# A change to a kernel

A Trainium2 kernel in raw Bass. Each change is traced through the code before it is run; then its result is given, and at the end why.

## The inputs

From the reference program:

~~~python
kernel_name = 'mk_sandwich_d4_jaxref_r8_0198a7'
~~~

The reference program's inputs, by name, type and shape:

~~~text
L0_attn_x: float32 [8, 256, 128]
L0_attn_w_q: float32 [128, 1024]
L0_attn_w_k: float32 [128, 1024]
L0_attn_w_v: float32 [128, 2048]
L0_attn_w_a: float32 [128, 16]
L0_attn_w_b: float32 [128, 16]
L0_attn_w_g: float32 [128, 2048]
L0_attn_w_out: float32 [2048, 128]
L0_attn_A_log: float32 [16]
L0_attn_dt_bias: float32 [16]
L0_attn_conv_q: float32 [1024, 4]
L0_attn_conv_k: float32 [1024, 4]
L0_attn_conv_v: float32 [2048, 4]
L0_attn_norm_w: float32 [128]
L0_ffn_wqkv: float32 [2, 128, 1536]
L0_ffn_q_scale: float32 [2, 64]
L0_ffn_k_scale: float32 [2, 64]
L0_ffn_wo: float32 [2, 512, 128]
L0_ffn_ln_g: float32 [2, 128]
L0_ffn_ln_b: float32 [2, 128]
L0_ffn_w1: float32 [2, 128, 682]
L0_ffn_b1: float32 [2, 682]
L0_ffn_w2: float32 [2, 341, 128]
L0_ffn_b2: float32 [2, 128]
L1_attn_W1_q: float32 [64, 256]
L1_attn_W2_q: float32 [64, 256]
L1_attn_W1_k: float32 [64, 128]
L1_attn_W2_k: float32 [64, 128]
L1_attn_Wv: float32 [128, 128]
L1_attn_bv: float32 [128]
L1_attn_Wo: float32 [128, 128]
L1_attn_bo: float32 [128]
L1_ffn_w1_w: float32 [512, 128]
L1_ffn_w1_s: float32 [512]
L1_ffn_w2_w: float32 [512, 128]
L1_ffn_w2_s: float32 [512]
L1_ffn_h1_w: float32 [512, 512]
L1_ffn_h1_s: float32 [512]
L1_ffn_h2_w: float32 [512, 512]
L1_ffn_h2_s: float32 [512]
L1_ffn_w3_w: float32 [128, 512]
L1_ffn_w3_s: float32 [128]
L2_attn_Wq: float32 [128, 1024]
L2_attn_Wk: float32 [128, 1024]
L2_attn_Wv: float32 [128, 1024]
L2_attn_Wo: float32 [1024, 128]
L2_ffn_gate_W: float32 [128, 8]
L2_ffn_gate_b: float32 [8]
L2_ffn_expert_W: float32 [8, 128, 128]
L2_ffn_expert_b: float32 [8, 128]
L3_attn_ln1_w: float32 [128]
L3_attn_ln1_b: float32 [128]
L3_attn_ln2_w: float32 [128]
L3_attn_ln2_b: float32 [128]
L3_attn_m1_W_in: float32 [512, 128]
L3_attn_m1_conv_w: float32 [256, 4]
L3_attn_m1_conv_b: float32 [256]
L3_attn_m1_W_xp: float32 [136, 256]
L3_attn_m1_W_dt: float32 [256, 8]
L3_attn_m1_dt_b: float32 [256]
L3_attn_m1_A_log: float32 [256, 64]
L3_attn_m1_D: float32 [256]
L3_attn_m1_W_out: float32 [128, 256]
L3_attn_m2_W_in: float32 [512, 128]
L3_attn_m2_conv_w: float32 [256, 4]
L3_attn_m2_conv_b: float32 [256]
L3_attn_m2_W_xp: float32 [136, 256]
L3_attn_m2_W_dt: float32 [256, 8]
L3_attn_m2_dt_b: float32 [256]
L3_attn_m2_A_log: float32 [256, 64]
L3_attn_m2_D: float32 [256]
L3_attn_m2_W_out: float32 [128, 256]
L3_ffn_w_gate: int32 [384, 128]
L3_ffn_w_up: int32 [384, 128]
L3_ffn_w_down: int32 [128, 384]
~~~

## The kernel

This version passes the check below. Parts that the changes do not touch are left out, as marked.

~~~python
from contextlib import ExitStack
import concourse.bass as bass
from concourse import mybir
F32 = mybir.dt.float32
BF16 = mybir.dt.bfloat16
I32 = mybir.dt.int32
ALU = mybir.AluOpType
ACT = mybir.ActivationFunctionType
AXX = mybir.AxisListType.X
P = 128
B, T, D = 8, 256, 128
NT = B * T // P
TPB = T // P
# ... lines 14 to 18 left out
        sb = lambda name, shape, dt=F32: ctx.enter_context(nc.sbuf_tensor(name, shape, dt))
        self.banks = ctx.enter_context(nc.psum_tensor("banks", [P, 8, 512], F32))
        self.bank = [self.banks[:, i, :] for i in range(8)]
        self.X = sb("residual", [P, NT, D])
        self.Y = sb("block_out", [P, NT, D])
        self.HT = sb("norm_featmajor", [P, B, PAD + T])
        self.H = sb("norm", [P, NT, D])
        self.ident = sb("ident", [P, P])
# ... lines 27 to 33 left out
    def sb(self, name, shape, dt=F32):
        return self.ctx.enter_context(self.nc.sbuf_tensor(f"{name}_{self.id}", shape, dt))
# ... lines 36 to 48 left out
def across(ap, n):
    return ap.unsqueeze(1).to_broadcast([ap.shape[0], n, *ap.shape[1:]])
# ... lines 51 to 72 left out
def layer_norm_steps(nc, dve, src, stats, mv, rstd, var_ready, rstd_ready, r, apply):
    HALF = NT // 2
    for half in range(2):
# ... lines 76 to 82 left out
        cols = slice(half * HALF, (half + 1) * HALF)
# ... lines 84 to 88 left out
def normalise(k, add_y=False, make_ht=True, src=None, affine=None, norm=True, meanwhile=None):
# ... lines 90 to 92 left out
    with Part(k) as p:
# ... lines 94 to 97 left out
        H = k.H
# ... lines 99 to 102 left out
        with nc.Block() as block:
# ... lines 104 to 108 left out
            def _(pool):
                nc.gpsimd.memset(half[:], -0.5)
                pool.drain()
                for n in range(2 * rounds):
                    cols = slice(n % 2 * NT // 2, (n % 2 + 1) * NT // 2)
# ... lines 114 to 179 left out
        normalise(k, add_y, meanwhile=weights)
# ... lines 181 to 249 left out
        normalise(k, add_y, meanwhile=weights)
# ... lines 251 to 289 left out
def lay_out_experts(i, d, np):
    E = 8
# ... lines 292 to 297 left out
def ffn_experts(k, add_y):
# ... lines 299 to 301 left out
    with Part(k) as p:
# ... lines 303 to 305 left out
        S, M, W, V = (p.sb(n, [P, NT, E]) for n in ("score", "mask", "weight", "tmp"))
# ... lines 307 to 309 left out
        AT = p.sb("weighted_act", [P, 2, E, D])
# ... lines 311 to 330 left out
        normalise(k, add_y, meanwhile=weights)
# ... lines 332 to 489 left out
def flash_attn(k, add_y):
# ... lines 491 to 493 left out
    HG = 4
    NP = H // HG
    with Part(k) as p:
# ... lines 497 to 502 left out
        S = p.sb("probs", [P, 2, 2, HG, T])
        SW = p.sb("weighted", [P, 2, HG, T])
        PT = p.sb("weighted_keymajor", [P, 2, HG * TPB, P])
        OT = p.sb("heads_out_featmajor", [P, 2, CB, T])
# ... lines 507 to 541 left out
        normalise(k, add_y, meanwhile=weights)
        with nc.Block() as block:
            @block.tensor
            def _(pe):
                pe.wait_ge(loaded, 96)
                def project(b, slot, n, i, o):
                    if i == 0:
                        pe.wait_ge(xb_ready, b + 1)
                    if n < 8:
                        for h in range(2):
                            c = n % 4 * 2 + h
                            mm = nc.tensor.matmul(o[:, h * T:(h + 1) * T], w["qk"[n // 4]][:, c * P:(c + 1) * P], xb[:, slot],
                                                  start=True, stop=True)
                    else:
                        t, h = (n - 8) // 2, (n - 8) % 2
                        mm = nc.tensor.matmul(o, xb[:, slot, t * P:(t + 1) * P], w["v"][:, h * 512:(h + 1) * 512],
# ... lines 558 to 563 left out
                def score(b, slot, j, u):
# ... lines 565 to 568 left out
                    for h in range(HG):
                        c, r = (j * HG + h) // 2, h % 2 * DK
                        mm = nc.tensor.matmul(k.bank[2 * u + h % 2][:, h // 2 * T:(h // 2 + 1) * T],
# ... lines 572 to 574 left out
                def turn(b, slot, j, u):
# ... lines 576 to 579 left out
                    for h in range(HG):
                        for kt in range(TPB):
                            at = h * TPB + kt
                            mm = nc.tensor.transpose(k.bank[4 + at // 4][:, at % 4 * P:(at % 4 + 1) * P],
                                                     SW[:, u, h, kt * P:(kt + 1) * P], k.ident[:])
                    mm.then_inc(turned, 1)
                def last_projection(slot, parts):
                    for n in parts:
                        t, c = n // CB, n % CB
                        mm = nc.tensor.matmul(k.bank[6][:, 256 + t * D:256 + (t + 1) * D], OT[:, slot, c, t * P:(t + 1) * P],
                                              wo[:, c, :], start=c == 0, stop=c == CB - 1)
                    return mm
                def values(b, slot, j, u):
# ... lines 593 to 596 left out
                    for h in range(HG):
                        hd = j * HG + h
                        at = h % 2 * 2 + h // 2
                        for kt in range(TPB):
                            mm = nc.tensor.matmul(k.bank[6][h % 2 * DK:(h % 2 + 1) * DK, h // 2 * P:(h // 2 + 1) * P],
                                                  v2[:, slot, kt, hd * DK:(hd + 1) * DK], PT[:, u, at * TPB + kt, :],
                                                  start=kt == 0, stop=kt == TPB - 1)
                    if u == 1 and j % 2 == 0 and not (isinstance(b, int) and b == 0):
                        mm = last_projection(1 - slot, range(4 * j, 4 * j + 8))
# ... lines 606 to 659 left out
                def out(b, slot, j, u):
                    act.wait_ge(heads, (b * NP + j) * 2 + u + 1)
                    if j == 2 and u == 1 and not (isinstance(b, int) and b == 0):
                        out_block(b - 1)
                    nc.scalar.activation(OT[:, slot, 2 * j:2 * j + 2, u * P:(u + 1) * P],
                                         k.bank[6][:, 0:2 * P].rearrange("p (c t) -> p c t", t=P), ACT.Copy).then_inc(heads_out, 1)
# ... lines 666 to 773 left out
def plucker_attn(k, add_y):
# ... lines 775 to 779 left out
    with Part(k) as p:
# ... lines 781 to 785 left out
        HALF, STEP = H // 2, P + DH
# ... lines 787 to 794 left out
        E = p.sb("probs", [P, 2, 4, T + P])
        rsum = p.sb("rsum", [P // 2, 2, T])
        OT = p.sb("heads_out_featmajor", [P, T])
# ... lines 798 to 801 left out
        ot_ready, final, done = (p.sem(n) for n in ("ot_ready", "final", "done"))
# ... lines 803 to 810 left out
        normalise(k, add_y, meanwhile=weights)
        with nc.Block() as block:
            @block.tensor
            def _(pe):
                pe.wait_ge(loaded, 80)
                def out_of(pe, b, g):
# ... lines 817 to 822 left out
                    for r in range(4):
                        h = 4 * g + r
                        first, last = h % HALF == 0, h % HALF == HALF - 1
# ... lines 826 to 909 left out
            def _(dve):
# ... lines 911 to 946 left out
                def spread(b):
                    if not (isinstance(b, int) and b == 0):
                        dve.wait_ge(heads, b * G)
                    for t in range(TPB):
                        for a in range(2):
                            cols = slice(a * P // 2, (a + 1) * P // 2)
# ... lines 953 to 1068 left out
def window_attention_layer(k, l, add_y):
    nc, H, DK, HALF = k.nc, 8, 64, 32
    CB, HG, NU, W0, W1 = H * DK // P, 4, 2, P, 192
    with Part(k) as p:
# ... lines 1073 to 1082 left out
        S = p.sb("scores", [P, 2, HG, W0 + W1])
        E = p.sb("probs", [P, 2, HG, W0 + T])
# ... lines 1085 to 1088 left out
        OT = p.sb("heads_out_featmajor", [P, CB, T])
# ... lines 1090 to 1119 left out
        with nc.Block() as block:
            @block.tensor
            def _(pe):
# ... lines 1123 to 1181 left out
                def turn_out(b, u):
                    pe.wait_ge(q["heads_out"], b * NU + u + 1)
                    for n in range(2 * TPB):
                        c, t = 2 * u + n // TPB, n % TPB
                        i = nc.tensor.transpose(k.bank[7][:, n * P:(n + 1) * P], O[:, t, c * P:(c + 1) * P], k.ident[:])
                    i.then_inc(q["o_turned"], 1)
# ... lines 1188 to 1218 left out
            def _(act):
                def move_v(b):
                    act.wait_ge(q["read_out"], b * TPB + TPB)
                    after(act, "heads", b * NU)
                    nc.scalar.activation(v[:], raw[:, :, 2, :], ACT.Copy).then_inc(q["v_moved"], 1)
                def read_out(b, t):
# ... lines 1225 to 1228 left out
                    nc.scalar.activation(raw[:, t], k.banks[:, 4:7, :], ACT.Copy).then_inc(q["read_out"], 1)
                def copy_turned(b, n):
                    act.wait_ge(q["turned"], b * 4 + n + 1)
                    nc.scalar.activation(qkT[:, n // 2, :, 0:P], k.bank[n].rearrange("p (c t) -> p c t", c=CB),
                                         ACT.Copy).then_inc(q["t_act"], 1)
# ... lines 1234 to 1242 left out
                def copy_probs(b, u):
                    for n in (0, 1):
                        act.wait_ge(q["p_turned"], (b * NU + u) * 3 + n + 1)
                        nc.scalar.activation(ET[:, u, 4 * n:4 * n + 4, :], k.bank[TB + n].rearrange("p (a t) -> p a t", t=P),
                                             ACT.Copy).then_inc(q["pt_act"], 1)
                def copy_out(b, u):
                    act.wait_ge(q["o_turned"], b * NU + u + 1)
                    nc.scalar.activation(OT[:, 2 * u:2 * u + 2, :], k.bank[7].rearrange("p (c t) -> p c t", t=T),
                                         ACT.Copy).then_inc(q["ot_ready"], 1)
# ... lines 1252 to 1271 left out
            def _(pool):
# ... lines 1273 to 1280 left out
                def front(b):
# ... lines 1282 to 1288 left out
                    for t in range(TPB):
                        pool.wait_ge(q["normed"], b * TPB + t + 1)
                        for a in range(2):
                            g.tensor_tensor(qk[:, t, a], qn[:, t, a], across(tab[:, t, a, 0, :], H), ALU.mult).then_inc(q["turned_part"], 1)
# ... lines 1293 to 1296 left out
            def _(dve):
# ... lines 1298 to 1351 left out
                def out(b, u):
                    dve.wait_ge(q["heads"], b * NU + u + 1)
                    vv.reciprocal(rs[:, u], rs[:, u])
                    dve.drain()
                    for t in range(TPB):
                        i = vv.tensor_tensor(O[:, t, u * 256:(u + 1) * 256].rearrange("p (h d) -> p h d", d=DK),
                                             hout[:, t], over(rs[:, u, :, t], DK), ALU.mult)
                    i.then_inc(q["heads_out"], 1)
                def add_y(b):
                    dve.wait_ge(q["final"], b + 1)
                    y = k.Y[:, bass.ds(b * TPB, TPB), :]
                    vv.tensor_tensor(y, k.bank[7][:, 0:TPB * D].rearrange("p (t d) -> p t d", d=D), y, ALU.add).then_inc(q["y_added"], 1)
                    dve.drain()
# ... lines 1365 to 1393 left out
def window_ffn_layer(k, l):
    nc, KB, CH = k.nc, 3, 512
    NCH, bpc = B * T // CH, CH // T
    with Part(k) as p:
# ... lines 1398 to 1409 left out
        with nc.Block() as block:
# ... lines 1411 to 1435 left out
            def _(dve):
                dve.sem_inc(out, 1)
# ... lines 1438 to 1440 left out
                with dve.Fori(0, NCH) as c:
                    for ob in range(KB):
                        dve.wait_ge(gated, c * KB + ob + 1)
                        nc.vector.scalar_tensor_tensor(out=hid[:, ob, :], in0=k.bank[ob], scalar=b1[:, 0, ob:ob + 1],
                                                       in1=gate[:, ob, :], op0=ALU.add, op1=ALU.mult).then_inc(prod, 1)
                    dve.wait_ge(down, c + 1)
                    y = k.Y[:, bass.ds(c * (CH // P), CH // P), :]
                    nc.vector.tensor_tensor(y, k.bank[6].rearrange("p (t d) -> p t d", d=D), y, ALU.add).then_inc(out, 1)
# ... lines 1449 to 1466 left out
def gated_delta(k, add_y):
    normalise(k, add_y)
    nc, H, DK, DV, HG = k.nc, 16, 64, 128, 4
    NG = H // HG
    NQ = B * NG
    KD, VD = H * DK, H * DV
    TH = NT * H
    LAG, DEPTH, RING, BK, BLOCKS = 2, 4, 4, 16, 8
    with Part(k) as p:
        wq, wk, wv = p.sb("wq", [P, KD]), p.sb("wk", [P, KD]), p.sb("wv", [P, VD])
        wg, wout = p.sb("wg", [P, VD]), p.sb("wout", [P, H, D])
        tri, hide, ident = p.sb("tri", [P, 2, P]), p.sb("hide", [P, P], BF16), p.sb("ident_bf16", [P, P], BF16)
# ... lines 1479 to 1481 left out
        delta_prologue(k, p, dict(wq=wq, wk=wk, wv=wv, wg=wg, wout=wout, tri=tri, hide=hide, ident=ident, merge=merge,
                                  halves=halves, taps=taps, expo=expo, g=g, nbeta=nbeta, lam=lam, nlam=nlam, dlast=dlast))
        qk, v = p.sb("qk", [P, RING, 4, T]), p.sb("v", [P, RING, TPB, HG, DV])
        AT, PT = p.sb("A_turned", [P, RING, TPB, HG, P]), p.sb("QK_turned", [P, RING, TPB, HG, P])
# ... lines 1486 to 1489 left out
        sse, rn = p.sb("norms", [P, RING, TPB, 2 * HG]), p.sb("norm_powers", [P, RING, TPB, 2 * HG])
        snb, sp, rq2 = (p.sb(n, [P, RING, TPB, HG]) for n in ("minus_beta_k", "beta_k", "q_power"))
        Tm, TT = p.sb("inv", [P, 2, TPB, HG, P]), p.sb("inv_turned", [P, 2, TPB, HG, P])
        step4, step5, step6 = (p.sb(f"steps{l}", [P, TPB, HG, P]) for l in (4, 5, 6))
        N, U = p.sb("blocks", [64, BK, BK]), p.sb("blocks_inv", [64, BK, BK])
# ... lines 1495 to 1505 stand in the diff
        def wait(eng, name, n):
            if isinstance(n, int) and n <= 0:
                return
            eng.wait_ge(q[name], n)
        def quads(eng, step, start):
            at = lambda b, hg: (b * NG + hg, b, hg)
            start()
            for s in range(NG):
                step(*[at(0, s - n) if s >= n else None for n in range(DEPTH)])
            with eng.Fori(1, B) as b:
                for s in range(NG):
# ... lines 1517 to 1526 stand in the diff
            @block.sync
            def _(sp_):
                def step(a, x1, x2, x3):
                    if a is not None:
                        qa, b, hg = a
                        wait(sp_, "AP", 2 * qa + 2)
                        for r in range(BLOCKS):
                            rows = slice(r * BK, (r + 1) * BK)
                            sp_.dma_start(blocks[0, r].rearrange("l j i -> j l i"),
                                          AT[rows, hg, :, :, rows].rearrange("j c h i -> j (c h) i")).then_inc(q["passed"], 16)
                        wait(sp_, "passed", 16 * BLOCKS * (qa + 1))
                        wait(sp_, "inverted", qa)
                        sp_.dma_start(N[:], blocks[0].rearrange("r l j i -> (r l) j i")).then_inc(q["there"], 16)
                        wait(sp_, "inverted", qa + 1)
                        wait(sp_, "zeroed", qa + 1)
                        sp_.dma_start(blocks[1].rearrange("r l j i -> (r l) j i"), U[:]).then_inc(q["passing"], 16)
                        wait(sp_, "passing", 16 * (qa + 1))
                        for r in range(BLOCKS):
                            rows = slice(r * BK, (r + 1) * BK)
                            sp_.dma_start(TT[rows, hg % 2, :, :, rows].rearrange("j c h i -> j (c h) i"),
                                          blocks[1, r].rearrange("l j i -> j l i")).then_inc(q["back"], 16)
                quads(sp_, step, lambda: None)
            @block.tensor
            def _(pe):
                mm, tr = nc.tensor.matmul, nc.tensor.transpose
                hd = lambda bank, h: k.bank[bank][:, h * P:(h + 1) * P]
                part = lambda h: slice(h % 2 * 64, h % 2 * 64 + 64)
                def project(a, n):
                    qa, b, hg = a
                    if n < 2:
                        wait(pe, "vtok", 2 * qa - 1 + n)
# ... lines 1558 to 1569 stand in the diff
                    x = k.HT[:, bass.ds(b, 1), PAD:].rearrange("p a t -> p (a t)")
                    for m in range(2):
                        i = mm(k.bank[4 + n % 2][:, m * T:(m + 1) * T], w[:, (first + m) * P:(first + m + 1) * P], x,
                               start=True, stop=True)
                    i.then_inc(q["proj"], 1)
                def decays(a, c):
# ... lines 1576 to 1578 left out
                    mm(k.bank[6 + c], tri[:, 1, :], flat(rD[:, c]), start=True, stop=False)
                    mm(k.bank[6 + c], ident[:], across(hide[:], HG), start=False, stop=True).then_inc(q["Dps"], 1)
                def sum_squares(a):
# ... lines 1582 to 1584 left out
                    for c in range(TPB):
                        for n in range(4):
                            i = mm(k.bank[6][:, c * 8 + n * 2:c * 8 + n * 2 + 2], sq[:, n, c * P:(c + 1) * P], halves[:],
# ... lines 1588 to 1594 left out
                def products(a, c):
# ... lines 1596 to 1601 left out
                    pe.sem_inc(q["through_pe"], 1)
                    cols = slice(c * P, (c + 1) * P)
# ... lines 1604 to 1608 left out
                def turn_v(a, c):
                    qa = a[0]
                    wait(pe, "gate", 2 * (qa - LAG) + c + 1)
                    if c == 0:
                        wait(pe, "silu_v", qa + 1)
                        wait(pe, "conv", 4 * qa + 3)
                    else:
                        wait(pe, "conv", 4 * qa + 4)
                    for h in range(HG):
                        i = tr(hd(4 + c, h), vT[:, h, c * P:(c + 1) * P], k.ident[:])
                    i.then_inc(q["vturn"], 1)
                def merge_y(e, l, c):
# ... lines 1621 to 1625 left out
                        wait(pe, "z", 2 * qe)
                    elif l == 1:
                        wait(pe, "T32", qe + 1)
                    else:
# ... lines 1630 to 1638 stand in the diff
                    s = (16, 32, 64)[l]
# ... lines 1640 to 1657 stand in the diff
                def solve(e, c):
                    qe, b, hg = e
                    wait(pe, "TTc", 4 * qe + 2 + c + 1)
                    if c == 0:
                        wait(pe, "vtok", 2 * qe + 1)
                    else:
                        wait(pe, "w1", qe + 1)
                    for h in range(HG):
                        i = mm(hd(c, h), TT[:, hg % 2, c, h, :], v[:, hg, c, h, :], start=True, stop=True)
                    i.then_inc(q["dps"], 1)
                def outputs(e, c):
# ... lines 1669 to 1672 left out
                    for h in range(HG):
                        i = mm(hd(2, h), PT[:, hg, c, h, :], v[:, hg, c, h, :], start=True, stop=True)
                    i.then_inc(q["Ops"], 1)
                def state(e):
                    qe, b, hg = e
                    wait(pe, "wd", qe + 1)
                    for n in range(2):
                        i = mm(k.bank[1][:, n * 256:(n + 1) * 256], ktok[:, hg, n, :],
                               wd[:, 2 * n:2 * n + 2, :].rearrange("p h d -> p (h d)"), start=True, stop=True)
                    i.then_inc(q["Sps"], 1)
                def from_state(e):
                    qe, b, hg = e
                    wait(pe, "S", qe + 1)
                    wait(pe, "TTc", 4 * qe + 4)
                    pe.sem_inc(q["through_pe"], 1)
                    for w in range(2):
                        for h in range(HG):
                            n = h // 2
                            i = mm(k.bank[h % 2 * 3][:, w * 256 + n * P:w * 256 + (n + 1) * P], qk[part(h), hg, 2 - 2 * w + n, P:],
                                   S[part(h), n, :], start=True, stop=True)
                    i.then_inc(q["KSQS"], 1)
                def turn_y(a, e, c):
                    qe = e[0]
                    wait(pe, "y", 2 * qe + c + 1)
                    if c == 0:
                        wait(pe, "gate", 2 * qe + 1)
                        if a is not None:
                            wait(pe, "vtok", 2 * a[0] + 1)
                    elif a is not None:
                        wait(pe, "conv", 4 * a[0] + 1)
# ... lines 1703 to 1722 stand in the diff
                    if x3:
                        turn_y(x1, x3, 0)
                    if x1:
                        turn_v(x1, 1)
                    if x2:
                        merge_y(x2, 0, 0)
                        merge_y(x2, 0, 1)
                        merge_t(x2, 0, 0)
                        merge_t(x2, 0, 1)
# ... lines 1732 to 1739 stand in the diff
                    if x0:
                        project(x0, 1)
                    if x3:
                        turn_y(x0, x3, 1)
                    if x2:
                        merge_t(x2, 1, 0)
                        merge_t(x2, 1, 1)
# ... lines 1747 to 1753 stand in the diff
                        merge_t(x2, 2, 0)
                    if x0:
                        sum_squares(x0)
                    if x2:
# ... lines 1758 to 1773 left out
                        solve(x2, 1)
                        project_gate(x0, x2, 1)
                    if x0:
                        turn_v(x0, 0)
# ... lines 1778 to 1783 stand in the diff
                def tap3(a, n):
                    qa, b, hg = a
                    wait(act, "proj", 4 * qa + n + 1)
                    if n == 0:
# ... lines 1788 to 1791 left out
                    act.sem_inc(q["through_act"], 1)
                    first = (hg * 2, 8 + hg * 2, 16 + hg * 4, 18 + hg * 4)[n]
                    for m in range(2):
                        dst = (qk[:, hg, m], qk[:, hg, 2 + m], vT[:, m], vT[:, 2 + m])[n]
                        i = fn(dst, k.bank[4 + n % 2][:, m * T:(m + 1) * T], ACT.Identity, scale=taps[:, first + m, 3:4])
                    i.then_inc(q["tap3"], 1)
                def exp_decay(a, c):
                    qa = a[0]
                    wait(act, "Dps", 2 * qa + c + 1)
                    fn(flat(Dm[:, c]), k.bank[6 + c], ACT.Exp).then_inc(q["Dexp"], 1)
                def silu_qk(a):
                    qa, b, hg = a
                    wait(act, "conv", 4 * qa + 2)
                    wait(act, "ssps", qa)
                    x = qk[:, hg].rearrange("p n t -> p (n t)")
                    fn(x, x, ACT.Silu).then_inc(q["silu_qk"], 1)
                def square_qk(a):
# ... lines 1809 to 1812 left out
                    fn(sq[:].rearrange("p n t -> p (n t)"), x, ACT.Square).then_inc(q["sq"], 1)
                def silu_v(a):
                    wait(act, "conv", 4 * a[0] + 4)
                    x = vT[:].rearrange("p n t -> p (n t)")
                    fn(x, x, ACT.Silu).then_inc(q["silu_v"], 1)
                def copy_k(a):
                    qa, b, hg = a
                    wait(act, "kturn", qa + 1)
                    fn(ktok[:, hg].rearrange("p n t -> p (n t)"), k.bank[7][:, 0:2 * P], ACT.Copy).then_inc(q["ktok"], 1)
                def copy_v(a, c):
                    qa, b, hg = a
                    wait(act, "vturn", 2 * qa + c + 1)
                    wait(act, "rn", qa + 1)
                    act.sem_inc(q["through_act"], 1)
                    for h in range(HG):
                        i = fn(v[:, hg, c, h, :], k.bank[4 + c][:, h * P:(h + 1) * P], ACT.Identity,
                               scale=rn[:, hg, c, HG + h:HG + h + 1])
                    i.then_inc(q["vtok"], 1)
# ... lines 1831 to 1838 stand in the diff
                    wait(act, "y", 2 * (qe - 1) + c + 1)
                    fn(flat(gate[:, c]), k.bank[4 + c], ACT.Silu).then_inc(q["gate"], 1)
                def scale_z(e, c):
# ... lines 1842 to 1844 left out
                    act.sem_inc(q["through_act"], 1)
                    for h in range(HG):
                        i = fn(v[:, hg, c, h, :], k.bank[c][:, h * P:(h + 1) * P], ACT.Identity, scale=sp[:, hg, c, h:h + 1])
                    i.then_inc(q["z"], 1)
                def copy_o(e):
                    qe, b, hg = e
                    wait(act, "Ops", 2 * qe + 1)
                    wait(act, "wd", qe + 1)
                    act.sem_inc(q["through_act"], 1)
                    fn(flat(v[:, hg, 0]), k.bank[2], ACT.Copy)
                    wait(act, "osum", 2 * qe)
                    fn(flat(sqo[:]), k.bank[2], ACT.Square).then_inc(q["O0"], 1)
                def square_o(e):
# ... lines 1858 to 1860 left out
                    fn(flat(sqo[:]), flat(v[:, hg, 1]), ACT.Square).then_inc(q["Osq"], 1)
# ... lines 1862 to 1868 left out
                def copy_y(e, c):
                    qe = e[0]
                    wait(act, "yTps", 2 * qe + c + 1)
                    fn(flat(yT[:, c]), k.bank[4], ACT.Copy).then_inc(q["yT"], 1)
# ... lines 1873 to 1913 left out
            def _(pool):
                tt = nc.gpsimd.tensor_tensor
                def alone():
                    pool.sem_inc(q["through_pool"], 1)
                def col(x, e, c):
                    return x[:, bass.ds(e[1] * (TPB * H) + e[2] * HG + c * H, HG)]
                def mask_g(a):
                    qa = a[0]
                    for c in range(TPB):
                        wait(pool, "Dps", 2 * (qa - 1) + c + 1)
                        alone()
                        tt(rD[:, c], across(tri[:, 0, :], HG), over(col(g, a, c), P), ALU.mult).then_inc(q["rD"], 1)
                def zero(a):
# ... lines 1927 to 1929 left out
                    nc.gpsimd.memset(TT[:, hg % 2], 0.0).then_inc(q["zeroed"], 1)
                def invert(a):
                    qa = a[0]
                    wait(pool, "there", 16 * (qa + 1))
                    wait(pool, "back", 16 * BLOCKS * qa)
# ... lines 1935 to 1946 left out
                    i.then_inc(q["inverted"], 1)
                def norm_powers(a):
# ... lines 1949 to 1951 left out
                    tt(rn[:, hg].rearrange("p c h -> p (c h)"), sse[:, hg].rearrange("p c h -> p (c h)"), expo[:],
                       ALU.pow).then_inc(q["rn"], 1)
                def weigh(e):
# ... lines 1955 to 1958 left out
                    tt(wd[:], v[:, hg, 0], over(col(dlast, e, 0), DV), ALU.mult).then_inc(q["wd"], 1)
                def gate_y(e, c):
# ... lines 1961 to 1970 left out
                    tt(v[:, hg, c], v[:, hg, c], gate[:, c], ALU.mult).then_inc(q["y"], 1)
                def step(x0, x1, x2, x3):
                    if x0:
                        mask_g(x0)
                    if x3:
                        weigh(x3)
                    if x1:
                        norm_powers(x1)
                    if x3:
                        gate_y(x3, 0)
                    if x1:
                        zero(x1)
                    if x3:
                        gate_y(x3, 1)
                    if x1:
                        invert(x1)
                quads(pool, step, lambda: pool.wait_ge(q["ready"], 2))
            @block.vector
            def _(dve):
# ... lines 1990 to 2001 stand in the diff
                    return x[:, bass.ds(e[1] * (TPB * H) + (e[2] * HG + c * H + h), 1)]
                def load_x(a):
                    qa, b, hg = a
                    wait(dve, "gps", 2 * (qa - LAG))
                    dve.sem_inc(q["through_dve"], 1)
                    vv.tensor_copy(xb[:], k.HT[:, bass.ds(b, 1), PAD:].rearrange("p a t -> p (a t)")).then_inc(q["xb"], 1)
                def conv(a, n):
                    qa, b, hg = a
                    wait(dve, "tap3", 4 * qa + n + 1)
                    first = (hg * 2, 8 + hg * 2, 16 + hg * 4, 18 + hg * 4)[n]
                    for j in (2, 1, 0):
                        back = 3 - j
                        for m in range(2):
                            dst = (qk[:, hg, m], qk[:, hg, 2 + m], vT[:, m], vT[:, 2 + m])[n]
                            i = stt(out=dst[:, back:], in0=k.bank[4 + n % 2][:, m * T:(m + 1) * T - back],
                                    scalar=taps[:, first + m, j:j + 1], in1=dst[:, back:], op0=ALU.mult, op1=ALU.add)
                        if j:
                            dve.drain()
                    i.then_inc(q["conv"], 1)
# ... lines 2021 to 2027 left out
                def turn_16(e):
                    qe, b, hg = e
                    wait(dve, "back", 16 * BLOCKS * (qe + 1))
                    wait(dve, "Yps", 6 * (qe - 1))
                    dve.sem_inc(q["through_dve"], 1)
# ... lines 2033 to 2039 left out
                def add_4(e, c):
# ... lines 2041 to 2043 left out
                    tt(t, packed(2 + c, 16), t, ALU.add).then_inc(q["TT4"], 1)
                def step_5(e, c):
# ... lines 2046 to 2048 left out
                    vv.tensor_copy(step5[96:128, c, :, 64:96], y[96:128, :, 1, :]).then_inc(q["Ystep"], 1)
                def turn_64(e):
                    qe, b, hg = e
                    wait(dve, "TTc", 4 * qe + 2)
                    vv.transpose(Tm[32:64, hg % 2, :, :, 0:32].rearrange("p c h t -> p (c h) t"),
                                 TT[0:32, hg % 2, :, :, 32:64].rearrange("p c h t -> p (c h) t")).then_inc(q["T64"], 1)
                def step_6(e, c):
                    wait(dve, "Yps", 6 * e[0] + 4 + c + 1)
                    vv.tensor_copy(step6[64:128, c, :, 0:64], packed(c, 64)[64:128, :, 0, :]).then_inc(q["Ystep"], 1)
# ... lines 2058 to 2072 left out
                def mask_products(a, c):
# ... lines 2074 to 2077 left out
                    dve.sem_inc(q["through_dve"], 1)
# ... lines 2079 to 2086 left out
                def subtract_memory(e):
                    qe, b, hg = e
                    wait(dve, "KSQS", qe + 1)
                    wait(dve, "vtok", 2 * qe + 2)
                    dve.sem_inc(q["through_dve"], 1)
                    for h in range(HG):
                        ks = k.bank[h % 2 * 3][:, h // 2 * P:(h // 2 + 1) * P]
                        i = stt(out=v[:, hg, 1, h, :], in0=ks, scalar=col(nlam, e, 1, h), in1=v[:, hg, 1, h, :],
                                op0=ALU.mult, op1=ALU.add)
                    i.then_inc(q["w1"], 1)
                def add_o(e):
                    qe, b, hg = e
                    wait(dve, "Ops", 2 * qe + 2)
                    dve.sem_inc(q["through_dve"], 1)
# ... lines 2101 to 2104 left out
                    tt(v[:, hg, 1], k.bank[2].rearrange("p (h t) -> p h t", h=HG), v[:, hg, 1], ALU.add).then_inc(q["O1"], 1)
                def sum_o(e, c):
                    qe, b, hg = e
                    wait(dve, "O0" if c == 0 else "Osq", qe + 1)
                    vv.tensor_reduce(os_[:, c], sqo[:], AXX, ALU.add)
                    dve.drain()
# ... lines 2111 to 2122 stand in the diff
                    if x2:
                        step_4(x2, 0)
                    if x3:
                        sum_o(x3, 1)
                    if x2:
                        step_4(x2, 1)
                        add_4(x2, 0)
# ... lines 2130 to 2137 stand in the diff
                        step_5(x2, 0)
                        step_5(x2, 1)
                    if x0:
                        conv(x0, 1)
                    if x2:
                        turn_64(x2)
                        step_6(x2, 0)
                    if x0:
# ... lines 2146 to 2152 stand in the diff
                        conv(x0, 3)
                        mask_products(x0, 0)
                    if x2:
                        subtract_memory(x2)
                        sum_o(x2, 0)
                    if x0:
                        mask_products(x0, 1)
                    if x1:
                        turn_16(x1)
# ... lines 2162 to 2167 stand in the diff
    with Part(k) as own:
        z, e, u, l, r = (own.sb(n, [P, NT, H]) for n in ("z", "e", "u", "l", "r"))
        hide, nw = own.sb("hide_f32", [P, P]), own.sb("norm_w", [P, 1])
        names = ("small", "rest", "ab", "z", "exped", "u", "logged", "alog", "g", "cum", "lam")
# ... lines 2172 to 2174 left out
        with nc.Block() as block:
            @block.sync
            def _(sp):
# ... lines 2178 to 2182 left out
                for n in ("wq", "wk", "wv", "wg", "wout", "merge", "halves", "taps", "expo"):
# ... lines 2184 to 2212 left out
            def _(dve):
# ... lines 2214 to 2216 left out
                v.tensor_tensor(z[:], ab[:, :, 0:H], across(al[:, 1, :], NT), ALU.add).then_inc(q["z"], 1)
# ... lines 2218 to 2238 left out
                v.tensor_copy(m["ident"][:], k.ident[:])
# ... lines 2240 to 2242 left out
def lay_out_mamba(i, d, np):
    E, N, R = 2 * D, 64, D // 16
# ... lines 2245 to 2269 left out
        normalise(k, add_y, meanwhile=weights)
# ... lines 2271 to 2279 left out
def add_norm_to_input(k, p, affine):
# ... lines 2281 to 2284 left out
    with nc.Block() as block:
        @block.gpsimd
        def _(pool):
            nc.gpsimd.memset(half[:], -0.5)
            pool.drain()
            for n in range(2):
                cols = slice(n * NT // 2, (n + 1) * NT // 2)
                pool.wait_ge(var_ready, n + 1)
                nc.gpsimd.tensor_tensor(rstd[:, cols], rstd[:, cols], half[:, cols], ALU.pow).then_inc(rstd_ready, 1)
# ... lines 2294 to 2306 left out
SCH = 512
# ... lines 2308 to 2322 left out
    m["wout"] = p.sb("w_out", [P, SE, D])
    return m
def mamba_inputs(k, m, mem):
# ... lines 2326 to 2328 left out
    with Part(k) as p:
# ... lines 2330 to 2339 left out
        with nc.Block() as block:
# ... lines 2341 to 2374 left out
            def _(act):
                act.wait_ge(q["loaded"], 112)
                for blk in (0, 1):
                    if blk == 1:
                        act.wait_ge(q["conved"], 1)
                    for c in range(SNC):
                        act.wait_ge(q["proj"], blk * 4 + c + 1)
                        nc.scalar.activation(xsrc[:, 2 * c:2 * c + 2, :], k.bank[blk * 4 + c].rearrange("p (b t) -> p b t", b=2),
                                             ACT.Copy).then_inc(q["xp_out"], 1)
# ... lines 2384 to 2402 left out
            def _(dve):
# ... lines 2404 to 2424 left out
                for c in range(SNC):
                    cols = slice(c * SCH, (c + 1) * SCH)
# ... lines 2427 to 2445 left out
                    v.tensor_copy(dtlo[:, cols], k.bank[c % 2 * 4 + 3][0:R, :]).then_inc(q["bc_read"], 1)
# ... lines 2447 to 2469 left out
def mamba_scan(k, m, mem):
# ... lines 2471 to 2473 left out
    with Part(k) as p:
# ... lines 2475 to 2500 left out
        with nc.Block() as block:
            @block.tensor
            def _(pe):
                pe.wait_ge(q["zeroed"], 1)
                def row(c, n, part, which, bank, ready):
                    cols = bass.ds(c * SCH, SCH)
# ... lines 2507 to 2545 left out
            def _(act):
# ... lines 2547 to 2550 left out
                def decay(c, n, s):
                    act.wait_ge(q["scanned"], c * SN + n + 3)
                    act.sem_inc(q["through_act"], 1)
# ... lines 2554 to 2558 left out
                def copy_b(c, n, s):
                    act.wait_ge(q["b_ready"], c * SN + n + 1)
                    act.wait_ge(q["dbx_ready"], c * SN + n + 1)
                    nc.scalar.activation(bsb[:, s, :], k.bank[BBANK], ACT.Copy).then_inc(q["bsb_ready"], 1)
# ... lines 2563 to 2589 left out
                    pool.sem_inc(q["through_pool"], 1)
# ... lines 2591 to 2597 left out
                    pool.sem_inc(q["through_pool"], 1)
# ... lines 2599 to 2684 left out
        normalise(k, add_y=True, make_ht=False)
# ... lines 2686 to 2719 left out
~~~

## The check

Each version is built for the chip and then run in the instruction-level simulator with its race detector on. The run must end, and the outputs must be finite and agree with the reference within bounds. A version can fail by a data race, a semaphore race, a deadlock, NaN or inf, wrong values, a read of memory that it has not written, or a refusal by the build. The simulator fills memory that was never written with NaN and refuses most reads of bytes that still belong to an earlier tile.

## Change 1, to the kernel above

~~~diff
--- before.py
+++ after.py
@@ -1495,11 +1495,12 @@
         tmp = p.sb("block_products", [64, BK, BK])
         wd, S = p.sb("weighted", [P, HG, DV]), p.sb("state", [P, 2, DV])
         gate, yT = p.sb("gate", [P, TPB, HG, DV]), p.sb("y_featmajor", [P, TPB, HG, P])
+        acc = p.sb("batch_out_featmajor", [P, T])
         sqo, os_, of = p.sb("out_squares", [P, HG, DV]), p.sb("out_norms", [P, TPB, HG]), p.sb("out_factors", [P, TPB, HG])
         names = ("ready", "proj", "Dps", "Yps", "TTps", "ssps", "kturn", "gps", "dps", "Ops", "Sps", "KSQS", "kkq", "vturn", "yTps",
                  "fin", "tap3", "Dexp", "silu_qk", "sq", "silu_v", "gate", "TTc", "z", "S", "vtok", "ktok", "yT", "Osq", "O0",
                  "xb", "conv", "T16", "Ystep", "TT4", "T32", "T64", "ss", "sp", "AP", "w1", "O1", "osum", "done", "rD", "zeroed",
-                 "inverted", "passed", "passing", "rn", "wd", "y", "there", "back", "through_pe", "through_pool", "through_act", "through_dve")
+                 "inverted", "passed", "passing", "rn", "wd", "y", "yturn", "yout", "there", "back", "through_pe", "through_pool", "through_act", "through_dve")
         q = {n: p.sem(n) for n in names}
         flat = lambda a: a.rearrange("p h t -> p (h t)")
         blocks = nc.dram_tensor("delta_blocks", (2, BLOCKS, TPB * HG, BK, BK), F32).ap()
@@ -1517,10 +1518,15 @@
                     step(*[at(b, s - n) if s >= n else at(b - 1, s - n + NG) for n in range(DEPTH)])
             for s in range(DEPTH - 1):
                 step(*[at(B - 1, NG + s - n) if n > s else None for n in range(DEPTH)])
+        def first(x):
+            return isinstance(x[1], int) and x[1] == 0
         def even(a, s):
             return a.rearrange("p h (n two s) -> p h n two s", two=2, s=s)[:, :, :, 0, :]
         def odd(a, s):
             return a.rearrange("p h (n two s) -> p h n two s", two=2, s=s)[:, :, :, 1, :]
+        def halves_of(a, s):
+            a = a.rearrange("p (n two s) -> p n two s", two=2, s=s)
+            return a[:, :, 0, :], a[:, :, 1, :]
         def packed(bank, s):
             return k.bank[bank][:, 0:HG * 64].rearrange("p (h n s) -> p h n s", h=HG, s=s)
         with nc.Block() as block:
@@ -1558,12 +1564,13 @@
                     if n == 0:
                         wait(pe, "yT", 2 * (qa - LAG - 1) + 1)
                     elif n == 1:
-                        wait(pe, "done", 2 * (qa - LAG - 1) + 1)
+                        if hg == NG - 1:
+                            wait(pe, "yout", b)
                     elif n == 2:
                         wait(pe, "yT", 2 * (qa - LAG))
                         wait(pe, "conv", 4 * qa + 1)
                     else:
-                        wait(pe, "done", 2 * (qa - LAG))
+                        wait(pe, "done", qa - LAG)
                         wait(pe, "conv", 4 * qa + 2)
                     pe.sem_inc(q["through_pe"], 1)
                     w, first = ((wq, hg * 2), (wk, hg * 2), (wv, hg * 4), (wv, hg * 4 + 2))[n]
@@ -1630,9 +1637,18 @@
                         wait(pe, "T64", qe + 1)
                     pe.sem_inc(q["through_pe"], 1)
                     for h in range(HG):
-                        i = mm(k.bank[c][:, h * 64:(h + 1) * 64].rearrange("p (n s) -> p n s", s=s), AT[:, hg, c, h, :],
-                               Tm[:, hg % 2, c, h, :].rearrange("p (n two s) -> p n two s", two=2, s=s)[:, :, 0, :],
-                               start=True, stop=True)
+                        cols = slice(h * 64, (h + 1) * 64)
+                        t = Tm[:, hg % 2, c, h, :]
+                        if l == 0:
+                            i = mm(k.bank[c][:, cols].rearrange("p (n s) -> p n s", s=s), AT[:, hg, c, h, :], halves_of(t, s)[0],
+                                   start=True, stop=True)
+                        elif l == 1:
+                            for n in range(2):
+                                r = slice(64 * n, 64 * n + 64)
+                                i = mm(k.bank[c][r, h * 64 + 32 * n:h * 64 + 32 * n + 32], AT[r, hg, c, h, r], t[r, 64 * n:64 * n + 32],
+                                       start=True, stop=True)
+                        else:
+                            i = mm(k.bank[c][64:128, cols], AT[0:64, hg, c, h, 64:], t[0:64, 0:64], start=True, stop=True)
                     i.then_inc(q["Yps"], 1)
                 def merge_t(e, l, c):
                     qe, b, hg = e
@@ -1640,18 +1656,30 @@
                     wait(pe, "Ystep", 6 * qe + 2 * l + c + 1)
                     if l == 2:
                         wait(pe, "TTc", 4 * qe + c + 1)
+                    pe.sem_inc(q["through_pe"], 1)
                     for h in range(HG):
-                        i = mm(k.bank[2 + c][:, h * 64:(h + 1) * 64].rearrange("p (n s) -> p n s", s=s),
-                               (step4, step5, step6)[l][:, c, h, :],
-                               TT[:, hg % 2, c, h, :].rearrange("p (n two s) -> p n two s", two=2, s=s)[:, :, 1, :],
-                               start=True, stop=True)
+                        cols = slice(h * 64, (h + 1) * 64)
+                        t = TT[:, hg % 2, c, h, :]
+                        if l == 0:
+                            i = mm(k.bank[2 + c][:, cols].rearrange("p (n s) -> p n s", s=s), step4[:, c, h, :], halves_of(t, s)[1],
+                                   start=True, stop=True)
+                        elif l == 1:
+                            for n in range(2):
+                                r = slice(64 * n, 64 * n + 64)
+                                i = mm(k.bank[2 + c][r, h * 64 + 32 * n:h * 64 + 32 * n + 32], step5[r, c, h, r],
+                                       t[r, 64 * n + 32:64 * n + 64], start=True, stop=True)
+                        else:
+                            i = mm(k.bank[2 + c][0:64, cols], step6[64:, c, h, 0:64], t[64:, 64:], start=True, stop=True)
                     i.then_inc(q["TTps"], 1)
                 def project_gate(a, e, c):
                     qe, b, hg = e
                     if a is not None:
                         wait(pe, "conv", 4 * a[0] + 3 + c)
                     else:
-                        wait(pe, "yT" if c == 0 else "done", 2 * qe)
+                        if c == 0:
+                            wait(pe, "yT", 2 * qe)
+                        else:
+                            wait(pe, "done", qe)
                     wait(pe, "xb", b + 1)
                     pe.sem_inc(q["through_pe"], 1)
                     mm(k.bank[4 + c], xb[:, c * P:(c + 1) * P], wg[:, hg * 512:(hg + 1) * 512], start=True, stop=True).then_inc(q["gps"], 1)
@@ -1703,20 +1731,26 @@
                     for h in range(HG):
                         i = tr(hd(4, h), v[:, e[2], c, h, :], k.ident[:])
                     i.then_inc(q["yTps"], 1)
-                def out(a, e, c):
+                def out(a, x1, e):
                     qe, b, hg = e
-                    wait(pe, "yT", 2 * qe + c + 1)
-                    if c == 0:
+                    wait(pe, "yT", 2 * qe + 2)
+                    if a is not None:
+                        wait(pe, "conv", 4 * a[0] + 2)
+                    else:
                         wait(pe, "gate", 2 * qe + 2)
-                        if a is not None:
-                            wait(pe, "vtok", 2 * a[0] + 2)
-                    else:
-                        wait(pe, "done", 2 * qe + 1)
-                        if a is not None:
-                            wait(pe, "conv", 4 * a[0] + 2)
+                        if x1 is not None:
+                            wait(pe, "vtok", 2 * x1[0] + 2)
                     for h in range(HG):
-                        i = mm(k.bank[5][:, 0:D], yT[:, c, h, :], wout[:, hg * HG + h, :], start=h == 0, stop=h == HG - 1)
+                        i = mm(k.bank[5][:, 0:T].rearrange("p (c t) -> p c t", c=TPB), wout[:, hg * HG + h, :], yT[:, :, h, :],
+                               start=h == 0, stop=h == HG - 1)
                     i.then_inc(q["fin"], 1)
+                def turn_out(x1, b):
+                    wait(pe, "done", (b + 1) * NG)
+                    if x1 is not None:
+                        wait(pe, "vtok", 2 * x1[0] + 2)
+                    for t in range(TPB):
+                        i = tr(k.bank[5][:, t * P:(t + 1) * P], acc[:, t * P:(t + 1) * P], k.ident[:])
+                    i.then_inc(q["yturn"], 1)
                 def step(x0, x1, x2, x3):
                     if x0:
                         decays(x0, 0)
@@ -1732,8 +1766,8 @@
                     if x0:
                         project(x0, 0)
                         decays(x0, 1)
-                    if x3:
-                        out(x1, x3, 0)
+                    if x3 and x3[2] == 0 and not first(x3):
+                        turn_out(x1, x3[1] - 1)
                     if x2:
                         merge_y(x2, 1, 0)
                         merge_y(x2, 1, 1)
@@ -1747,7 +1781,7 @@
                     if x0:
                         project(x0, 2)
                     if x3:
-                        out(x0, x3, 1)
+                        out(x0, x1, x3)
                     if x2:
                         merge_y(x2, 2, 0)
                         merge_y(x2, 2, 1)
@@ -1778,6 +1812,7 @@
                     if x2:
                         outputs(x2, 1)
                 quads(pe, step, lambda: pe.wait_ge(q["ready"], 2))
+                turn_out(None, B - 1)
             @block.scalar
             def _(act):
                 fn = nc.scalar.activation
@@ -1831,8 +1866,13 @@
                 def copy_t(e, l, c):
                     qe, b, hg = e
                     wait(act, "TTps", 6 * qe + 2 * l + c + 1)
-                    s = (16, 32, 64)[l]
-                    fn(odd(TT[:, hg % 2, c], s), packed(2 + c, s), ACT.Copy).then_inc(q["TTc"], 1)
+                    if l == 1:
+                        t = packed(2 + c, 32)
+                        fn(TT[0:32, hg % 2, c, :, 32:64], t[0:32, :, 0, :], ACT.Copy)
+                        i = fn(TT[64:96, hg % 2, c, :, 96:128], t[64:96, :, 1, :], ACT.Copy)
+                    else:
+                        i = fn(TT[0:64, hg % 2, c, :, 64:128], packed(2 + c, 64)[0:64, :, 0, :], ACT.Copy)
+                    i.then_inc(q["TTc"], 1)
                 def silu_gate(e, c):
                     qe = e[0]
                     wait(act, "gps", 2 * qe + c + 1)
@@ -1990,12 +2030,10 @@
                 vv = nc.vector
                 tt, stt = vv.tensor_tensor, vv.scalar_tensor_tensor
                 def start():
-                    vv.memset(k.Y[:], 0.0)
                     vv.memset(Tm[:], 0.0)
                     vv.memset(step4[:], 0.0)
                     vv.memset(tmp[:], 0.0)
-                    for s in (step5, step6):
-                        vv.tensor_copy(s[:].rearrange("p c h t -> p (c h) t"), across(k.ident[:], TPB * HG))
+                    vv.memset(step5[:], 0.0)
                     dve.drain()
                     vv.engine_nop().then_inc(q["ready"], 2)
                 def col(x, e, c, h):
@@ -2111,12 +2149,19 @@
                     tt(os_[:, c], os_[:, c], rq2[:, hg, c], ALU.mult)
                     dve.drain()
                     vv.tensor_scalar_add(os_[:, c], os_[:, c], 1e-5).then_inc(q["osum"], 1)
-                def add_y(e, c):
+                def add_y(e):
                     qe, b, hg = e
-                    wait(dve, "fin", 2 * qe + c + 1)
+                    wait(dve, "fin", qe + 1)
+                    y = k.bank[5][:, 0:T]
+                    if hg == 0:
+                        i = vv.tensor_copy(acc[:], y)
+                    else:
+                        i = tt(acc[:], y, acc[:], ALU.add)
+                    i.then_inc(q["done"], 1)
+                def copy_out(b):
+                    wait(dve, "yturn", b + 1)
                     dve.sem_inc(q["through_dve"], 1)
-                    y = k.Y[:, bass.ds(b * TPB + c, 1), :].rearrange("p a d -> p (a d)")
-                    tt(y, k.bank[5][:, 0:D], y, ALU.add).then_inc(q["done"], 1)
+                    vv.tensor_copy(k.Y[:, bass.ds(b * TPB, TPB), :].rearrange("p a d -> p (a d)"), k.bank[5][:, 0:T]).then_inc(q["yout"], 1)
                 def step(x0, x1, x2, x3):
                     if x0 and x0[2] == LAG:
                         load_x(x0)
@@ -2130,8 +2175,8 @@
                         add_4(x2, 1)
                         dve.drain()
                         turn_blocks(x2, "T32")
-                    if x3:
-                        add_y(x3, 0)
+                    if x3 and x3[2] == 0 and not first(x3):
+                        copy_out(x3[1] - 1)
                     if x0:
                         conv(x0, 0)
                     if x2:
@@ -2146,7 +2191,7 @@
                         conv(x0, 2)
                         norms(x0)
                     if x3:
-                        add_y(x3, 1)
+                        add_y(x3)
                     if x2:
                         step_6(x2, 1)
                     if x0:
@@ -2162,6 +2207,7 @@
                     if x2:
                         add_o(x2)
                 quads(dve, step, start)
+                copy_out(B - 1)
 def delta_prologue(k, p, m):
     nc, H, TH = k.nc, 16, NT * 16
     wab, al = p.sb("wab", [P, 2 * H]), p.sb("alog_dtbias", [P, 2, H])
~~~

### Trace

1. Hunks in order.
- Allocation: `acc` [P, T] fp32 (1 KiB per partition) and semaphores `yturn`, `yout`.
- Helpers: `first(x)` and `halves_of`.
- `project`: the n=1 wait becomes `yout` for hg 3 only, and the n=3 wait becomes `done, qa - LAG`.
- `merge_y`/`merge_t`: block-restricted matmuls for l=1,2 (banks 0 to 3), plus a `through_pe` increment.
- `project_gate`: the tail wait is renumbered.
- `out`: one feature-major product into bank 5. New `turn_out` transposes `acc` into bank 5.
- PE `step` and tail: the calls move.
- `copy_t`: partial copies.
- `start`: `k.Y` memset and `step6` fill dropped; `step5` zeroed.
- DVE: `add_y` accumulates in `acc`; `copy_out` writes `k.Y`.

2. Names. Does `first` collide? `project`, `tap3` and `conv` assign a local `first`, but the `step` functions only call it, so they see the outer function. Items are `(qa, b, hg)`; `x[1]` is b. Space grows by 1 KiB and the total cannot be formed from the printed lines.

3. merge_y, l=1. For n=0, `AT[0:64, .., 0:64]` and `t[0:64, 0:32]` give [64, 32] in `k.bank[c][0:64, h*64 : h*64+32]`. For n=1, rows 64:128 and columns 64:96 go to partitions 64:128, columns h*64+32 onward. The printed reader `step5[96:128, c, :, 64:96], y[96:128, :, 1, :]` lies in the n=1 area; the companion line is left out. The dropped terms pair a block of the triangular matrix with zero blocks of `Tm`, so the needed rows keep their sums.

4. l=2. `AT[0:64, hg, c, h, 64:]` times `t[0:64, 0:64]` writes partitions 64:128, columns h*64..h*64+63. `step_6` reads `packed(c, 64)[64:128, :, 0, :]`, exactly those. `Tm[0:64, 0:64]` was completed by `turn_64`, which fills rows 32:64, columns 0:32, and PE waits `T64`.

5. merge_t and the missing identity. Formerly the identity passed old TT rows through, and `copy_t` rewrote all odd columns. Now `step5` is zero except for its steps, so output rows 0:32 are Yᵀ·TT[32:64, 32:64], and `copy_t` writes only `TT[0:32, .., 32:64]` and `TT[64:96, .., 96:128]`. Diagonal blocks stay as they were; the overwritten blocks had been zeroed by `zero`. At l=2, `step6[64:, c, h, 0:64]` times `t[64:, 64:]` gives partitions 0:64, copied to `TT[0:64, .., 64:128]`.

6. Is unwritten `step6` read? Only [64:, .., 0:64] is read, and `step_6` writes that same rectangle first, signalling the awaited `Ystep`. The rest is never touched. `step5` is read in whole 64×64 blocks, which `vv.memset(step5[:], 0.0)` covers before `ready`.

7. Counts: each merge call still increments `Yps`/`TTps` once, and `copy_t` still increments `TTc` once on its last instruction. `turn_64` at 4qe+2 and `from_state` at 4qe+4 stay valid.

8. Row tiles in one bank. The n=0 and n=1 matmuls use different row tiles and the same bank, with no wait between. The Trainium skill's PSUM page measures the collision for different row tiles in one bank × quadrant, though it also quotes a vendor rule naming the whole bank. Here n=0 writes quadrants 0-1 and n=1 quadrants 2-3, which are disjoint. The l=2 write of bank c from rows 0:64 into quadrants 2-3 follows l=1 through `T64`; merge_t l=2 follows through `TTc`. Each matmul has start and stop both true, so no open sum loses bits. Operand bases agree (0 or 64), and output bases are 0 or 64.

9. `out`. `wout[:, hg*HG+h, :]` is [dv, d] and `yT[:, :, h, :]` is [dv, 2, 128]; the product is [d, 256], under 512 columns, accumulated over h=0..3 with start only at h=0. It holds the transpose of the old result. Both yT halves are guarded by `yT, 2*qe + 2`. Could `copy_y` of the next quad overwrite yT early? It waits `yTps` from a `turn_y` issued after this `out`; per the TensorE page matmuls complete in program order.

10. Bank 5, middle trip with x0=(b,3), qa=4b+3, x3 qe=4b.
- `turn_v(x1,1)` waits `gate` 2(x1−2)+2, the previous step's `project_gate(x2,1)` reader.
- `turn_out(x1,b-1)` waits `done` 4b and `vtok` 2·x1+2, the reader of `turn_v`.
- `project(x0,1)` waits `vtok` 2qa and `yout` b, which `copy_out(b-1)` raises to b.
- `out` waits `conv` 4qa+2, the reader of `project(x0,1)`.
- `project(x0,3)` waits `done` qa−2 = qe+1, raised by `add_y(x3)`.
- `project_gate(..,1)` waits `conv` 4qa+4.

Every handover is closed. For hg≠3, `vtok` alone covers `project(x0,1)`, since `turn_v` is then the previous user.

11. First trip. b=0, s=3: `first(x3)` is true, so no turn; `yout, 0` is skipped by the `n <= 0` return. In Fori at b=1, `turn_out(…,0)` waits `done` 4, reached after quad 3 at s=2 of that iteration.

12. Tail. x3 has hg 1, 2, 3, so no turn. s=0: x1 exists and `out` waits `vtok`. s=1,2: x1 is None, the last bank-5 user is the preceding step's `project_gate` for this quad, covered by `gate` 2qe+2. `project_gate` with a None waits `done, qe`, the add of qe−1 in that step. Then `turn_out(None, 7)` waits `done` 32, the total, and `copy_out(7)` waits `yturn` 8 = 7+1.

13. Can the moved calls deadlock? DVE's `copy_out` stands where `add_y(x3,0)` stood and needs a transpose at the old `out(…,0)` position. The needed `done` comes from the step before. DVE `step_6(x2,0)` precedes `add_y(x3)` and needs `merge_y(x2,2,0)`, which follows `out` on PE; `out` needs only `conv(x0,1)`, issued earlier on DVE, and `yT`. PE then goes on to `merge_y`, releasing DVE. `sum_squares` also precedes the left-out stretch where `project(x0,3)` must stand.

14. `acc`. At hg 0 it is overwritten by `tensor_copy` after `fin`, which follows `turn_out` on PE, so the transposes have read it. At hg 1..3 it is read on the engine that wrote it a step earlier; the DVE hazard in the Vector page is answered by `dve.drain()` in `sum_o` of the step between. PE reads it only after `done`.

15. `k.Y`. With the memset gone, `copy_out(0..7)` covers columns 2b, 2b+1, all 16. The transposes put [token, d] at t*128, matching "p a d -> p (a d)". PSUM to SBUF on DVE is legal, all fp32.

16. Weighing. No fault found. The riskiest new access is `turn_out`'s overwrite of bank 5 between `turn_v` and `project(x0,1)`, closed by `wait(pe, "vtok", 2 * x1[0] + 2)` before it and `wait(pe, "yout", b)` after it. Remaining doubt lies in the row-tile writes to one bank and in left-out waits. The forecast is a pass.

Verdict before the run: it passes the check (chance of passing: 84 in 100).

### Result

The version failed with a data race.

~~~text
PsumBankConflict: PSUM bank conflict (core 0): PE WRITE(banks) and the earlier Activation READ(banks) both use PSUM bank 4, partitions 0-31, and nothing orders them: the earlier instruction is Activation instruction #1404 and engine PE is only synchronized with Activation instructions through #1399.
Prior Instruction I-3354 : ACT Activation wait:S[yTps_3]>=59 out=[dt.float32@y_featmajor_3_set:[[1024, 128], [1, 512]]] in=[dt.float32@banks_set+2048:[[4096, 128], [1, 512]], 0, 1, 0] func=ActivationFunctionType.Copy  update:S[yT_3]++1
Current Instruction I-2275 :  PE Matmult wait:S[y_3]>=60 out=[dt.float32@banks_set+2048:[[4096, 128], [1, 128]]] in=[dt.float32@ident_set:[[128, 128], [1, 128]], dt.float32@v_3_set+1536:[[4096, 128], [1, 128]]] start_tensor_calc=True stop_tensor_calc=True is_transpose=True tile_size=(128, 128) tile_position=(0, 0) 
~~~

## Trying a fix

The message sets `turn_y` for c=1 on PE, waiting `y` >= 60, against `copy_y` for c=0 on ACT, waiting `yTps` >= 59. Both numbers give qe=29: 2*29+1+1 = 60 and 2*29+0+1 = 59. Quad 29 is x3 in the first tail step, where x0 is None. `turn_y` for both halves writes bank 4, so the second must follow the reader of the first. With x0 present, `project(x0, 0)` waits `yT` 2*(qa-LAG-1)+1 = 2*qe+1 in between. In the tail only the old `out(x1, x3, 0)` made that wait; the change moved it behind the second `turn_y`, as `yT` 2*qe+2. A repair must supply `yT` 2*qe+1 before the c=1 transposes when `a` is None, which an `else` in `turn_y` does for all three tail steps. The other printed tail users of banks 4 and 5 keep waits of their own.

~~~diff
--- before.py
+++ after.py
@@ -1729,4 +1729,6 @@
                     elif a is not None:
                         wait(pe, "conv", 4 * a[0] + 1)
+                    else:
+                        wait(pe, "yT", 2 * qe + 1)
                     for h in range(HG):
                         i = tr(hd(4, h), v[:, e[2], c, h, :], k.ident[:])
~~~

`yT` reaches 2*qe+1 only when `copy_y(e, 0)` has read bank 4, so the c=1 transposes can no longer overwrite it. The next increment of `yT` needs the transposes behind this wait, so the count cannot be raced. The old `out` made the same wait earlier in the step, which speaks against a deadlock. The failure came in the tail, so the main loop likely held; `turn_out(None, B - 1)`, the last `copy_out` and the final values remain untested. Chance of passing: 88 in 100.

The patched version passed the check.

The pass confirms that the missing wait was the fault and that no second one lay behind it in the simulator; the patched version was not run on a chip. The patch cures the race: the new wait stands only before the c = 1 transposes of the three tail steps, which were ordered in this way in the passing kernel too. Every part of the change stays, and the printed code shows no second place to mend.

## Why change 1 failed

The rule that decides the case is in the message and on the Trainium skill's PSUM page: two engines that use one bank and quadrant need an order between them. Before the change the `yT` wait of the first `out` call supplied it, and PE's in-order queue carried it to the second `turn_y`. A chip is exposed too: overlap raises `PSUM_COLLISION`, and a late copy would read the c = 1 data (not run).

The trace in hindsight. No step followed bank 4. Step 10 traced the middle trip for bank 5 only and concluded "Every handover is closed"; step 12 walked the tail, again for bank 5. Step 9 came nearest: it quoted `yT, 2*qe + 2` and asked whether yT is overwritten early, but never asked whether bank 4, the source of that copy, is. Step 16 accordingly placed the risk at bank 5 and the remaining doubt in row tiles and left-out waits, while the missing wait showed in the printed lines of `turn_y`.

The minus line `wait(pe, "yT", 2 * qe + c + 1)` was a removed wait. Listing what it ordered at c = 0 leads to `turn_y(x0, x3, 1)`, whose printed branches give no wait but `y` for c = 1 with `a` None.

Step 1 slips slightly: the added `through_pe` increment is in `merge_t` only, since `merge_y` already had one. The counts of step 12, `done` 32 and `yturn` 8, hold.

To carry over. When a call carrying a wait is merged or moved later on an in-order queue, list every later instruction that the wait ordered, in other banks too, and recheck each in the drain steps where an operand is None.
